# A change to a kernel

A Trainium2 kernel in raw Bass. Each change is traced through the code before it is run; then its result is given, and at the end why.

## The inputs

From the reference program:

~~~python
kernel_name = 'mk_conv_seq_d1_conv_nchw512_04e874'
_drawn_inputs = setup_inputs
def setup_inputs(seed: int = 0):
    np.random.seed(seed)
    _w = jnp.asarray
    def _rec_inputs():
        import jax
        import jax.numpy as jnp
        _gk = jax.random.key(seed)
        x = 7.22e-05 + 1 * jax.random.normal(jax.random.fold_in(_gk, 1), (16, 512, 32, 32), jnp.float32)
        return x
    x = _rec_inputs()
    def _L0_conv_setup():
        import jax, jax.numpy as jnp
        import numpy as np
        NUM_GROUPS = 32
        EPS = 1e-06
        def group_norm(x, gamma, beta):
            B, C, H, W = x.shape
            xg = x.reshape(B, NUM_GROUPS, C // NUM_GROUPS, H, W)
            mean = xg.mean(axis=(2, 3, 4), keepdims=True)
            var = xg.var(axis=(2, 3, 4), keepdims=True)
            xn = ((xg - mean) * jax.lax.rsqrt(var + EPS)).reshape(B, C, H, W)
            return xn * gamma[None, :, None, None] + beta[None, :, None, None]
        def conv1x1(x, w, b):
            return jnp.einsum('bchw,oc->bohw', x, w) + b[None, :, None, None]
        key = jax.random.key(seed)
        B, C, H, W = (16, 512, 32, 32)
        ks = jax.random.split(key, 12)
        s = 1.0 / np.sqrt(C)
        return {'x': jax.random.normal(ks[0], (B, C, H, W), dtype=jnp.float32), 'gn_gamma': jnp.ones((C,), dtype=jnp.float32), 'gn_beta': jnp.zeros((C,), dtype=jnp.float32), 'wq': jax.random.normal(ks[1], (C, C), dtype=jnp.float32) * s, 'bq': jnp.zeros((C,), dtype=jnp.float32), 'wk': jax.random.normal(ks[2], (C, C), dtype=jnp.float32) * s, 'bk': jnp.zeros((C,), dtype=jnp.float32), 'wv': jax.random.normal(ks[3], (C, C), dtype=jnp.float32) * s, 'bv': jnp.zeros((C,), dtype=jnp.float32), 'wp': jax.random.normal(ks[4], (C, C), dtype=jnp.float32) * s, 'bp': jnp.zeros((C,), dtype=jnp.float32)}
    _L0_conv_all = _L0_conv_setup()
    _L0_conv_in = {k: v for k, v in _L0_conv_all.items() if k in ('gn_gamma', 'gn_beta', 'wq', 'bq', 'wk', 'bk', 'wv', 'bv', 'wp', 'bp', )}
    del _L0_conv_all
    return {
        "x": x,
        "L0_conv_gn_gamma": _L0_conv_in["gn_gamma"],
        "L0_conv_gn_beta": _L0_conv_in["gn_beta"],
        "L0_conv_wq": _L0_conv_in["wq"],
        "L0_conv_bq": _L0_conv_in["bq"],
        "L0_conv_wk": _L0_conv_in["wk"],
        "L0_conv_bk": _L0_conv_in["bk"],
        "L0_conv_wv": _L0_conv_in["wv"],
        "L0_conv_bv": _L0_conv_in["bv"],
        "L0_conv_wp": _L0_conv_in["wp"],
        "L0_conv_bp": _L0_conv_in["bp"],
    }
def setup_inputs(seed=0):
    import zlib
    import numpy as np
    out = dict(_drawn_inputs(seed))
    spreads = {'L0_conv_gn_gamma': (1.0, 0.551),
     'L0_conv_gn_beta': (0.0, 0.1),
     'L0_conv_bq': (0.0, 0.8),
     'L0_conv_bk': (0.0, 0.8),
     'L0_conv_bv': (0.0, 0.1),
     'L0_conv_bp': (0.0, 0.1)}
    factors = {}
    for name, (base, spread) in spreads.items():
        noise = np.random.default_rng([zlib.crc32(name.encode()), seed]).standard_normal(out[name].shape)
        drawn = base * np.exp(spread * noise) if base else spread * noise
        out[name] = jnp.asarray(drawn.astype(out[name].dtype))
    for name, factor in factors.items():
        out[name] = (out[name] * factor).astype(out[name].dtype)
    return out
~~~

## The kernel

This version passes the check below. Parts that the changes do not touch are left out, as marked.

~~~python
from contextlib import ExitStack
import numpy as np
import concourse.bass as bass
from concourse import mybir
F32 = mybir.dt.float32
F32R = mybir.dt.float32r
ALU = mybir.AluOpType
ACT = mybir.ActivationFunctionType
AX = mybir.AxisListType
GAMMA, BETA, BQ, BK, BV, BP = range(6)
LEFT = {name: n for n, name in enumerate(("A11", "A12", "A22", "S1", "S2", "S3", "S4"))}
SPLIT = {name: n + 1 for n, name in enumerate(("A22", "S1", "A11", "S3", "S2", "A12", "S4"))}
RAW = {name: n + 1 for n, name in enumerate(("S1", "S3", "S2", "S4"))}
RIGHT = {name: n for n, name in enumerate(("T1", "T3", "T2", "T4"))}
def build(nc, x, wq, wk, wv, wpt, vecs, scratch, out):
    B, C, N = x.shape
    P = 128
    KC = C // P
    KH = KC // 2
    NT = N // P
    HN = N // 2
    HT = NT // 2
    GROUP = C // 32
    EPS = 1e-6
    SCALE = float(C) ** -0.5
    BN_OUT = 6
    Q = 32
    NQ = P // Q
    PAIRS = NT // 2
    GW = HN // 2
    WARM_UP = 5
    STAT_STEPS = 12
    LOWEST = -3.0e38
    def tile_of(n):
        return n // 2 + HT * (n % 2)
    def at_start(b):
        return isinstance(b, int) and b == 0
    ctx = ExitStack()
    with ctx:
        def sb(name, shape, dt=F32):
            return ctx.enter_context(nc.sbuf_tensor(name, shape, dt))
        def sem(name):
            return ctx.enter_context(nc.semaphore(name))
        x_hi = sb("x_hi", [P, KC, N], F32R)
        x_lo = sb("x_lo", [P, KC, N], F32R)
        tv_hi = sb("tv_hi", [P, NT, C], F32R)
        tv_lo = sb("tv_lo", [P, NT, C], F32R)
        g_hi = sb("g_hi", [P, KC, C], F32R)
        g_lo = sb("g_lo", [P, KC, C], F32R)
        m_hi = sb("m_hi", [P, KC, C], F32R)
        m_lo = sb("m_lo", [P, KC, C], F32R)
        with ExitStack() as early:
            w_q, w_k, w_v, w_pt = [early.enter_context(nc.sbuf_tensor(n, [P, KC, C], F32))
                                   for n in ("w_q", "w_k", "w_v", "w_pt")]
            bias_dot = early.enter_context(nc.sbuf_tensor("bias_dot", [P, 3, C], F32))
        up_hi = sb("up_hi", [P, 2, NT * HN], F32R)
        up_lo = sb("up_lo", [P, 2, NT * HN], F32R)
        x_in = sb("x_in", [P, KC, N])
        prob = sb("prob", [P, 2, N])
        blocks_in = sb("blocks_in", [P, 2, N])
        blocks_out = sb("blocks_out", [P, N])
# ... lines 62 to 66 left out
        u_bias = sb("u_bias", [P, KC])
# ... lines 68 to 72 left out
        k_const = sb("k_const", [P, 1])
# ... lines 74 to 93 left out
        row_max = sb("row_max", [P, 2])
# ... lines 95 to 97 left out
        ps = ctx.enter_context(nc.psum_tensor("ps", [P, 8, HN], F32))
# ... lines 99 to 101 left out
        s_wv, s_wpt = sem("s_wv"), sem("s_wpt")
# ... lines 103 to 110 left out
        s_const = sem("s_const")
        s_var_eps = sem("s_var_eps")
        s_rstd = sem("s_rstd")
        s_kdot = sem("s_kdot")
        s_bdot = sem("s_bdot")
        s_g, s_m = sem("s_g"), sem("s_m")
        s_u = sem("s_u")
        s_prod = {n: sem(f"s_prod{n}") for n in range(1, 8)}
        s_v = sem("s_v")
        s_vfree = sem("s_vfree")
        s_o = sem("s_o")
        s_whi = sem("s_whi")
        s_xhi = sem("s_xhi")
        s_thi = sem("s_thi")
        s_w12 = sem("s_w12")
        s_uhi = sem("s_uhi")
        s_s1, s_s12, s_s125 = sem("s_s1"), sem("s_s12"), sem("s_s125")
        s_exp = sem("s_exp")
        s_pthi = sem("s_pthi")
        s_vhi = sem("s_vhi")
        s_wlo = sem("s_wlo")
# ... lines 132 to 135 left out
        s_bias = sem("s_bias")
# ... lines 137 to 140 left out
        s_xlo = sem("s_xlo")
        s_traw = sem("s_traw")
        s_tlo = sem("s_tlo")
        s_raw = sem("s_raw")
        s_ulo = sem("s_ulo")
        s_e11, s_e22, s_e21 = sem("s_e11"), sem("s_e22"), sem("s_e21")
        s_max12 = sem("s_max12")
        s_rmax = sem("s_rmax")
# ... lines 149 to 154 left out
        s_res = sem("s_res")
        block = ctx.enter_context(nc.Block())
        def image_rows(ap, b, chunk):
            return ap[bass.ds(b, 1), chunk * P:(chunk + 1) * P, :].rearrange("a p i -> p (a i)")
# ... lines 159 to 161 left out
        def by_half(ap):
            return ap.rearrange("p (s n) -> p s n", s=2)
        def half_of(buf, n):
            return buf[:, n // 2, n % 2 * HN:(n % 2 + 1) * HN]
        def left_all(operand, name, kk):
            at = (LEFT[name] * KH + kk) * GW
            return operand[:, :, at:at + GW]
        def left_tile(operand, name, kk, p):
            at = (LEFT[name] * KH + kk) * GW + p % 2 * P
            return operand[:, p // 2, at:at + P]
        def right(xs, tvs, name, kk):
            if name in RIGHT:
                return tvs[:, RIGHT[name] * KH + kk, :]
            k, half = int(name[1]) - 1, int(name[2]) - 1
            return xs[:, KH * k + kk, half * HN:(half + 1) * HN]
        def pt_tile(operand, n):
            at = (n // 2 % 2 + 2 * (n % 2)) * P
            keys = operand[:, n // HT, :].rearrange("p (t i) -> p t i", t=NT)[:, :, at:at + P]
            return keys.rearrange("p t (q a) -> p t q a", a=Q)
        def fetched(n):
            return blocks_in[:, n % 2, :].rearrange("p (q t a) -> p t q a", q=NQ, t=NT)
# ... lines 183 to 189 left out
        def res_b(g):
            return half_of(blocks_in, g)
        def key_half(k, half):
            return x_in[:, k, half * HN:(half + 1) * HN]
        def t_raw(name, kk, first):
            n = RIGHT[name] * KH + kk
            if first:
                return half_of(blocks_in if n >= 4 else prob, n % 4)
            return key_half(*{"T1": (kk, 0), "T3": (kk, 1), "T2": (KH + kk, 1), "T4": (KH + kk, 0)}[name])
        def bank_of(p, name):
            return ps[:, p % 2 * 4 + ("E11", "E12", "E21", "E22").index(name), :]
        @block.sync
        def _(sp):
# ... lines 203 to 231 left out
            def body(b, has_next):
                if has_next:
                    sp.wait_ge(s_tlo, 8 * b + 8)
                    if at_start(b):
                        sp.wait_ge(s_dotq, 2)
                    for k in range(KC):
                        sp.dma_start(x_in[:, k, :], image_rows(x, b + 1, k)).then_inc(s_x[k], 16)
                for n in range(NT):
                    if n == NT - 1:
                        load_a(b, 0)
                        load_a(b, 1)
                    spill(b, n)
                    fetch(b, n)
                for g in range(KC):
                    load_b(b, g)
                store_a(b, 0)
                load_a(b, 2)
                store_a(b, 1)
                load_a(b, 3)
                store_a(b, 2)
                store_a(b, 3)
                for g in range(KC):
                    store_b(b, g)
            sp.dma_start(vec[:], vecs).then_inc(s_vec, 16)
            for k in range(KC):
                sp.dma_start(w_q[:, k, :], wq[k * P:(k + 1) * P, :]).then_inc(s_wq[k], 16)
            sp.dma_start(w_pt[:], wpt.rearrange("(k p) c -> p k c", p=P)).then_inc(s_wpt, 16)
            for k in range(0, KC, 2):
                sp.dma_start(x_in[:, k, :], image_rows(x, 0, k)).then_inc(s_x[k], 16)
            body(0, True)
            with nc.sync.Fori(1, B - 1) as b:
                body(b, True)
            body(B - 1, False)
            for g in range(2):
                sp.wait_ge(s_out_a[g], 16 * 2 * B)
            sp.wait_ge(s_out_b, 16 * KC * B)
        @block.gpsimd
        def _(pool):
# ... lines 270 to 285 left out
        def _(pe):
            def three(acc, left_hi, left_lo, right_hi, right_lo, start, stop, adds=False):
                nc.tensor.matmul(acc, left_hi, right_hi, start=start, stop=False, skip_group_check=adds)
                nc.tensor.matmul(acc, left_hi, right_lo, start=False, stop=False, skip_group_check=adds)
                return nc.tensor.matmul(acc, left_lo, right_hi, start=False, stop=stop, skip_group_check=adds)
            def u_turn(b, kk, i):
                if at_start(b):
                    pe.wait_ge(s_wlo, KC * kk + i + 1)
                else:
                    if kk == 0 and i == 0:
                        pe.wait_ge(s_xlo, KC * b + KC)
                    pe.wait_ge(s_res, 2 * KC * b - 2 * KC + KC * kk + i + 1)
                chunk = kk + KH * (i % 2)
                half = (1, 1, 0, 0)[i]
                cols = slice(chunk * P, (chunk + 1) * P)
                pix = slice(half * HN, (half + 1) * HN)
                for k in range(KC):
                    if at_start(b) and kk == 0 and i == 0:
                        pe.wait_ge(s_xlo, k + 1)
                    last = three(ps[:, 4 * kk + i, :], g_hi[:, k, cols], g_lo[:, k, cols], x_hi[:, k, pix],
                                 x_lo[:, k, pix], k == 0, k == KC - 1)
                last.then_inc(s_u, 1)
            def operands(b, p, left=None, rhs=None):
                if p == 0 and left:
                    pe.wait_ge(s_ulo, 14 * b + 7 + SPLIT[left])
                if p == 0 and rhs:
                    pe.wait_ge(s_tlo, 8 * b + KH * RIGHT[rhs] + KH)
# ... lines 313 to 368 left out
            def o_by_key(b, grp):
                pe.wait_ge(s_ptlo, NT * b + HT * grp + HT)
                for j in range(NT):
                    for g in range(KC):
                        last = o_step(grp, g, j)
                        if j == NT - 1:
                            last.then_inc(s_o, 1)
                    if j < NT - 1:
                        last.then_inc(s_vfree, 1)
            def body(b, has_next):
                for kk in range(KH):
                    for i in range(4):
                        u_turn(b, kk, i)
                p1(b, 0)
                p7(b, 0)
                p6(b, 0)
                p2(b, 0)
                p5(b, 0)
                for p in range(1, PAIRS):
                    p1(b, p)
                    p2(b, p)
                    p3(b, p - 1)
                    p6(b, p)
                    p4(b, p - 1)
                    p7(b, p)
                    p5(b, p)
                v_turn(b, 0)
                p3(b, PAIRS - 1)
                v_turn(b, 1)
                p4(b, PAIRS - 1)
                for j in range(2, NT):
                    v_turn(b, j)
                o_by_chunk(b, 0)
                if has_next:
                    o_by_key(b, 1)
                else:
                    o_by_chunk(b, 1)
# ... lines 406 to 418 left out
            for g in range(KC):
                for k in range(KC):
                    last = nc.tensor.matmul(ps[:, 4 + g, :], w_v[:, k, g * P:(g + 1) * P], w_pt[:, k, :],
                                            start=(k == 0), stop=(k == KC - 1))
                last.then_inc(s_m, 1)
            pe.wait_ge(s_wlo, KC)
            body(0, True)
            with nc.tensor.Fori(1, B - 1) as b:
                body(b, True)
            body(B - 1, False)
        @block.scalar
        def _(act):
            def split_left(kk, name, src, bias=None):
                if bias is None:
                    nc.scalar.activation(left_all(up_hi, name, kk), by_half(src), ACT.Copy).then_inc(s_uhi, 1)
# ... lines 434 to 436 left out
            def split_pair(b, kk):
                n = KH * b + kk
                turn = 8 * b + 4 * kk
                bias = [u_bias[:, kk + KH * i:kk + KH * i + 1] for i in range(2)]
                act.wait_ge(s_u, turn + 1)
                nc.scalar.activation(raw_of("W12", kk), ps[:, 4 * kk, :], ACT.Identity, bias=bias[0]).then_inc(s_w12, 1)
                act.wait_ge(s_u, turn + 2)
                split_left(kk, "A22", ps[:, 4 * kk + 1, :], bias[1])
                act.wait_ge(s_raw, 4 * n + RAW["S1"])
                split_left(kk, "S1", raw_of("S1", kk))
                act.wait_ge(s_u, turn + 3)
                split_left(kk, "A11", ps[:, 4 * kk + 2, :], bias[0])
                act.wait_ge(s_raw, 4 * n + RAW["S3"])
                split_left(kk, "S3", raw_of("S3", kk))
                act.wait_ge(s_raw, 4 * n + RAW["S2"])
                split_left(kk, "S2", raw_of("S2", kk))
                act.wait_ge(s_u, turn + 4)
                split_left(kk, "A12", ps[:, 4 * kk + 3, :], bias[1])
                if kk == KH - 1:
                    copy_s1(b, 0)
                act.wait_ge(s_raw, 4 * n + RAW["S4"])
                split_left(kk, "S4", raw_of("S4", kk))
# ... lines 459 to 475 left out
            def exponent(b, n):
                act.wait_ge(s_shift, NT * b + n + 1)
                if n >= 2:
                    act.wait_ge(s_blocks, NT * b + n - 1)
                at = n // 2 % 2 * 4 + n % 2 * 2
                nc.scalar.activation(prob[:, n % 2, :], ps[:, at:at + 2, :].rearrange("p a i -> p (a i)"), ACT.Exp,
                                     bias=neg_shift[:, n % 2:n % 2 + 1],
                                     accum_out=row_sum[:, n % 2:n % 2 + 1]).then_inc(s_exp, 1)
            def split_pt(b, n):
                act.wait_ge(s_fetch, 16 * (NT * b + n + 1))
                act.wait_ge(s_prod[4], PAIRS * b + 2 * (n // HT) + 2)
                nc.scalar.activation(pt_tile(up_hi, n), fetched(n), ACT.Copy).then_inc(s_pthi, 1)
            def split_v(b, j):
                act.wait_ge(s_v, NT * b + j + 1)
                nc.scalar.activation(tv_hi[:, j, :], ps[:, j, :], ACT.Copy).then_inc(s_vhi, 1)
            def split_x(b, k):
                act.wait_ge(s_y, KC * b + k + 1)
                nc.scalar.activation(x_hi[:, k, :], x_in[:, k, :], ACT.Identity,
                                     bias=vec[:, BETA, k:k + 1]).then_inc(s_xhi, 1)
            def split_t(b, name, kk, first=False):
                n = RIGHT[name] * KH + kk
                act.wait_ge(s_traw, 8 * b + n + 1)
                if not first:
                    if n < NT - 1:
                        act.wait_ge(s_vfree, (NT - 1) * b - (NT - 1) + n + 1)
                    else:
                        act.wait_ge(s_o, 2 * KC * b)
                nc.scalar.activation(tv_hi[:, n, :], t_raw(name, kk, first), ACT.Copy).then_inc(s_thi, 1)
            def body(b, has_next):
                for kk in range(KH):
                    split_pair(b, kk)
# ... lines 507 to 531 left out
                split_v(b, 7)
                split_pt(b, 7)
                if has_next:
                    for k in range(KC):
                        split_x(b + 1, k)
                    for name in RIGHT:
                        for kk in range(KH):
                            split_t(b + 1, name, kk)
            for k in range(KC):
                act.dma_start(w_k[:, k, :], wk[k * P:(k + 1) * P, :]).then_inc(s_wk[k], 16)
            for k in range(1, KC, 2):
                act.dma_start(x_in[:, k, :], image_rows(x, 0, k)).then_inc(s_x[k], 16)
            act.dma_start(w_v[:], wv.rearrange("(k p) c -> p k c", p=P)).then_inc(s_wv, 16)
            def split_weight(dst, g, scale, made, bank):
                act.wait_ge(made, g + 1)
                nc.scalar.activation(dst[:, g, :], ps[:, bank + g, :], ACT.Copy, scale=scale).then_inc(s_whi, 1)
# ... lines 548 to 551 left out
                split_x(0, k)
            for g in range(KC):
                split_weight(m_hi, g, 1.0, s_m, 4)
            for name in RIGHT:
                for kk in range(KH):
                    split_t(0, name, kk, first=True)
            act.wait_ge(s_bias, 2)
            act.wait_ge(s_bdot, 3 * KC)
            act.wait_ge(s_tlo, 8)
            body(0, True)
            with nc.scalar.Fori(1, B - 1) as b:
                body(b, True)
            body(B - 1, False)
        @block.vector
        def _(dve):
            def moments(b, k):
                dve.wait_ge(s_x[k], 16 * (b + 1))
                for n in range(2):
                    last = nc.vector.bn_stats(bn[:, k, n * BN_OUT:(n + 1) * BN_OUT], key_half(k, n))
                last.then_inc(s_bn, 1)
# ... lines 572 to 585 left out
            def group_stats(b):
                s = STAT_STEPS * b
                dve.wait_ge(s_bn, KC * b + KC)
                dve.sem_inc(s_met, 1)
                for k in range(KC):
                    last = nc.vector.bn_aggr(means[:, k, :], bn[:, k, :])
                last.then_inc(s_stat, 1)
                group_mean(s + 1, stat, mean)
                dve.wait_ge(s_stat, s + 5)
                nc.vector.tensor_tensor(dev[:], means[:, :, 0], group_means, ALU.subtract).then_inc(s_stat, 1)
                dve.wait_ge(s_stat, s + 6)
                nc.vector.tensor_tensor(sq[:], dev[:], dev[:], ALU.mult).then_inc(s_stat, 1)
                dve.wait_ge(s_stat, s + 7)
                nc.vector.tensor_tensor(ex[:, 0:KC], sq[:], means[:, :, 1], ALU.add).then_inc(s_stat, 1)
                group_mean(s + 8, ex, var)
            def centre(b):
                dve.wait_ge(s_rstd, b + 1)
                nc.vector.tensor_tensor(gain[:], rstd[:], vec[:, GAMMA, :], ALU.mult).then_inc(s_gain, 1)
                dve.wait_ge(s_gain, b + 1)
                for k in range(KC):
                    nc.vector.tensor_scalar(x_in[:, k, :], x_in[:, k, :], mean[:, 2 * k:2 * k + 1], gain[:, k:k + 1],
                                            ALU.subtract, ALU.mult).then_inc(s_y, 1)
            def split_x(b, k):
                dve.wait_ge(s_xhi, KC * b + k + 1)
                nc.vector.scalar_tensor_tensor(out=x_lo[:, k, :], in0=x_in[:, k, :], scalar=vec[:, BETA, k:k + 1],
                                               in1=x_hi[:, k, :].bitcast(F32), op0=ALU.add,
                                               op1=ALU.subtract).then_inc(s_xlo, 1)
            def raw_t(b, kk, name, first=False):
                dst = t_raw(name, kk, first)
                t1, t2 = t_raw("T1", kk, first), t_raw("T2", kk, first)
                beta = vec[:, BETA, KH + kk:KH + kk + 1]
                if name == "T1":
                    nc.vector.tensor_tensor(dst, key_half(kk, 1), key_half(kk, 0), ALU.subtract).then_inc(s_traw, 1)
                    return
                dve.wait_ge(s_traw, 8 * b + {"T3": 1, "T2": 3, "T4": 5}[name] + kk)
                src, scalar, other = {"T3": (key_half(KH + kk, 1), beta_step[:, kk:kk + 1], key_half(kk, 1)),
                                      "T2": (key_half(KH + kk, 1), beta, t1),
                                      "T4": (key_half(KH + kk, 0), beta, t2)}[name]
                nc.vector.scalar_tensor_tensor(out=dst, in0=src, scalar=scalar, in1=other, op0=ALU.add,
                                               op1=ALU.subtract).then_inc(s_traw, 1)
            def split_t(b, name, kk, first=False):
                n = RIGHT[name] * KH + kk
                dve.wait_ge(s_thi, 8 * b + n + 1)
                nc.vector.tensor_tensor(tv_lo[:, n, :], t_raw(name, kk, first), tv_hi[:, n, :].bitcast(F32),
                                        ALU.subtract).then_inc(s_tlo, 1)
            def column_sums(n, src, width, dst):
                nc.vector.tensor_reduce(dot_q[:, 0:width], src.rearrange("p (c r) -> p c r", r=Q), AX.X, ALU.add,
                                        apply_transpose=True).then_inc(s_dotq, 1)
                dve.wait_ge(s_dotq, n + 1)
                for q in range(NQ):
                    last = nc.vector.tensor_copy(dot_4[0:Q, q, 0:width], dot_q[q * Q:(q + 1) * Q, 0:width])
                last.then_inc(s_dot4, 1)
                dve.wait_ge(s_dot4, n + 1)
                nc.vector.tensor_reduce(dot_s[0:Q, 0:width], dot_4[0:Q, :, 0:width].rearrange("p q c -> p c q"), AX.X,
                                        ALU.add).then_inc(s_dots, 1)
                dve.wait_ge(s_dots, n + 1)
                for a in range(NQ):
                    last = nc.vector.tensor_copy(dst[a * Q:(a + 1) * Q, :], dot_s[0:Q, 0:width].rearrange(
                        "p (m a) -> p m a", a=NQ)[:, :, a])
                last.then_inc(s_dot, 1)
# ... lines 646 to 655 left out
            def split_pair(b, kk):
                n = KH * b + kk
                bias = [u_bias[:, kk + KH * i:kk + KH * i + 1] for i in range(2)]
                w22, w11, w21 = [ps[:, 4 * kk + i, :] for i in range(1, 4)]
                if kk == 1 and not at_start(b):
                    dve.wait_ge(s_out_b, 16 * KC * b)
                dve.wait_ge(s_w12, n + 1)
                dve.wait_ge(s_uhi, 7 * n + SPLIT["A22"])
                raw_left("S1", kk, w22, bias[1], "W12", ALU.add, False)
                split_left(kk, "A22", w22, bias[1])
                dve.wait_ge(s_uhi, 7 * n + SPLIT["S1"])
                split_left(kk, "S1", raw_of("S1", kk))
                dve.wait_ge(s_uhi, 7 * n + SPLIT["A11"])
                raw_left("S3", kk, w11, bias[0], "W12", ALU.subtract, False)
                split_left(kk, "A11", w11, bias[0])
                raw_left("S2", kk, w11, bias[0], "S1", ALU.subtract, True)
                dve.wait_ge(s_uhi, 7 * n + SPLIT["S3"])
                split_left(kk, "S3", raw_of("S3", kk))
                dve.wait_ge(s_uhi, 7 * n + SPLIT["S2"])
                split_left(kk, "S2", raw_of("S2", kk))
                dve.wait_ge(s_uhi, 7 * n + SPLIT["A12"])
                split_left(kk, "A12", w21, bias[1])
                raw_left("S4", kk, w21, bias[1], "S2", ALU.subtract, False)
                dve.wait_ge(s_uhi, 7 * n + SPLIT["S4"])
                split_left(kk, "S4", raw_of("S4", kk))
# ... lines 681 to 710 left out
            def shift(n):
                t, at = tile_of(n), n % 2
                nc.vector.scalar_tensor_tensor(out=neg_shift[:, at:at + 1], in0=row_max[:, at:at + 1],
                                               scalar=t_bias[:, t:t + 1], in1=t_bias[:, t:t + 1], op0=ALU.add,
                                               op1=ALU.subtract, reverse1=True).then_inc(s_shift, 1)
# ... lines 716 to 721 left out
            def transpose_blocks(b, n):
                if not (at_start(b) and n == 0):
                    dve.wait_ge(s_spill, 16 * NQ * (NT * b + n))
                dve.wait_ge(s_scaled, NT * b + n + 1)
                nc.vector.transpose(blocks_out[:].rearrange("p (q t a) -> p t q a", q=NQ, t=NT),
                                    prob[:, n % 2, :].rearrange("p (t q a) -> p t q a", q=NQ, a=Q)
                                    ).then_inc(s_blocks, 1)
            def split_pt(b, n):
                dve.wait_ge(s_pthi, NT * b + n + 1)
                nc.vector.tensor_tensor(pt_tile(up_lo, n), fetched(n), pt_tile(up_hi, n).bitcast(F32),
                                        ALU.subtract).then_inc(s_ptlo, 1)
            def split_v(b, j):
                dve.wait_ge(s_vhi, NT * b + j + 1)
                nc.vector.tensor_tensor(tv_lo[:, j, :], ps[:, j, :], tv_hi[:, j, :].bitcast(F32),
                                        ALU.subtract).then_inc(s_vlo, 1)
            def result(b, grp, g):
                dve.wait_ge(s_o, 2 * KC * b + KC * grp + g + 1)
                if grp == 0:
                    dve.wait_ge(s_res_a[g % 2], 16 * (2 * b + g // 2 + 1))
                    rows = res[:, g % 2, :]
                else:
                    dve.wait_ge(s_res_b[g], 16 * (b + 1))
                    rows = res_b(g)
                acc = ps[:, KC * grp + g, :]
                nc.vector.scalar_tensor_tensor(out=rows, in0=acc, scalar=o_bias[:, g:g + 1], in1=rows, op0=ALU.add,
                                               op1=ALU.add).then_inc(s_res, 1)
            def bias_product(which, weight, arrived, column, k, before):
                dve.wait_ge(arrived, 16)
                if k == 0:
                    nc.vector.tensor_scalar(bias_dot[:, which, :], weight[:, 0, :], vec[:, column, 0:1], None,
                                            ALU.mult).then_inc(s_bdot, 1)
                else:
                    dve.wait_ge(s_bdot, before)
                    nc.vector.scalar_tensor_tensor(out=bias_dot[:, which, :], in0=weight[:, k, :],
                                                   scalar=vec[:, column, k:k + 1], in1=bias_dot[:, which, :],
                                                   op0=ALU.mult, op1=ALU.add).then_inc(s_bdot, 1)
            def add_kdot(b, k, dst):
                if k == 0:
                    nc.vector.tensor_scalar(dst, x_in[:, 0, :], k_row[:, 0:1], k_const[:],
                                            ALU.mult, ALU.add).then_inc(s_kdot, 1)
                else:
                    dve.wait_ge(s_kdot, KC * b + k)
                    nc.vector.scalar_tensor_tensor(out=dst, in0=x_in[:, k, :], scalar=k_row[:, k:k + 1], in1=dst,
                                                   op0=ALU.mult, op1=ALU.add).then_inc(s_kdot, 1)
            def image_sums(b, kdot):
                dve.wait_ge(s_kdot, KC * b + KC)
                column_sums(b + 1, kdot, N // Q, t_bias)
            def body(b, has_next):
                for kk in range(KH):
                    split_pair(b, kk)
                if at_start(b):
                    for k in range(KC):
                        add_kdot(0, k, x_in[:, 0, :])
                    image_sums(0, x_in[:, 0, :])
                e11(b, 0)
                for p in range(1, PAIRS):
                    e22(b, p - 1)
# ... lines 779 to 818 left out
                split_pt(b, 7)
                if has_next:
                    group_stats(b + 1)
                result(b, 0, 0)
                if has_next:
                    centre(b + 1)
                result(b, 0, 1)
                if has_next:
                    for k in range(KC):
                        split_x(b + 1, k)
                result(b, 0, 2)
                if has_next:
                    for k in range(KC):
                        add_kdot(b + 1, k, blocks_out[:])
                result(b, 0, 3)
                if has_next:
                    image_sums(b + 1, blocks_out[:])
                    for name in RIGHT:
                        for kk in range(KH):
                            raw_t(b + 1, kk, name)
                    for name in ("T1", "T3", "T2"):
                        for kk in range(KH):
                            split_t(b + 1, name, kk)
                result(b, 1, 0)
                result(b, 1, 1)
                if has_next:
                    for kk in range(KH):
                        split_t(b + 1, "T4", kk)
                result(b, 1, 2)
                result(b, 1, 3)
            def split_weight(dst_hi, dst_lo, g, scale, n, bank):
                dve.wait_ge(s_whi, n + 1)
                nc.vector.scalar_tensor_tensor(out=dst_lo[:, g, :], in0=ps[:, bank + g, :], scalar=scale,
                                               in1=dst_hi[:, g, :].bitcast(F32), op0=ALU.mult,
                                               op1=ALU.subtract).then_inc(s_wlo, 1)
            dve.wait_ge(s_vec, 16)
            for k in range(KC):
                bias_product(0, w_k, s_wk[k], BQ, k, 2 * k - 1)
                bias_product(1, w_q, s_wq[k], BK, k, 2 * k)
            for k in range(KC):
                bias_product(2, w_pt, s_wpt, BV, k, 2 * KC + k)
            dve.wait_ge(s_bdot, 3 * KC)
            column_sums(0, bias_dot[:].rearrange("p w c -> p (w c)"), 3 * C // Q,
# ... lines 862 to 870 left out
            nc.vector.tensor_tensor(k_tmp[:, 1, :], k_row[:], vec[:, BETA, :], ALU.mult).then_inc(s_bias, 1)
            dve.wait_ge(s_bias, 6)
            nc.vector.tensor_reduce(k_sum[:], k_tmp[:], AX.X, ALU.add).then_inc(s_bias, 1)
            dve.wait_ge(s_bias, 7)
            nc.vector.scalar_tensor_tensor(out=k_const[:], in0=k_sum[:, 0:1], scalar=SCALE, in1=k_sum[:, 1:2],
                                           op0=ALU.mult, op1=ALU.add).then_inc(s_bias, 1)
            for k in range(KC):
                moments(0, k)
            dve.wait_ge(s_const, 5)
            group_stats(0)
            for g in range(2):
                split_weight(g_hi, g_lo, g, SCALE, g, 0)
            centre(0)
            for g in range(2, KC):
                split_weight(g_hi, g_lo, g, SCALE, g, 0)
            for k in range(KC):
                split_x(0, k)
            for g in range(KC):
                split_weight(m_hi, m_lo, g, 1.0, KC + g, 4)
            for name in RIGHT:
                for kk in range(KH):
                    raw_t(0, kk, name, first=True)
            for name in RIGHT:
                for kk in range(KH):
                    split_t(0, name, kk, first=True)
            body(0, True)
            with nc.vector.Fori(1, B - 1) as b:
                body(b, True)
            body(B - 1, False)
def kernel(**inputs):
# ... lines 901 to 915 left out
    args = [nc.dram_tensor(n, a.shape, mybir.dt.from_np(a.dtype), kind="ExternalInput").ap() for n, a in arrays.items()]
    out = nc.dram_tensor("out", (b, c, h * w), F32, kind="ExternalOutput").ap()
    scratch = nc.dram_tensor("scratch", (h * w // 128, 4, 32, 4, h * w // 4), F32, kind="Internal").ap()
    build(nc, *args, scratch, out)
    result = run_bass_kernel_spmd(nc, [arrays], core_ids=[0])
    return result.results[0]["out"].reshape(b, c, h, w)
~~~

## The check

Each version is built for the chip and then run in the instruction-level simulator with its race detector on. The run must end, and the outputs must be finite and agree with the reference within bounds. A version can fail by a data race, a semaphore race, a deadlock, NaN or inf, wrong values, a read of memory that it has not written, or a refusal by the build. The simulator fills memory that was never written with NaN and refuses most reads of bytes that still belong to an earlier tile.

## Change 1, to the kernel above

~~~diff
--- before.py
+++ after.py
@@ -114,6 +114,9 @@
         s_kdot = sem("s_kdot")
         s_bdot = sem("s_bdot")
         s_g, s_m = sem("s_g"), sem("s_m")
+        s_u0, s_e0 = sem("s_u0"), sem("s_e0")
+        s_u0hi, s_u0lo = sem("s_u0hi"), sem("s_u0lo")
+        s_max0 = sem("s_max0")
         s_u = sem("s_u")
         s_prod = {n: sem(f"s_prod{n}") for n in range(1, 8)}
         s_v = sem("s_v")
@@ -169,6 +172,15 @@
         def left_tile(operand, name, kk, p):
             at = (LEFT[name] * KH + kk) * GW + p % 2 * P
             return operand[:, p // 2, at:at + P]
+        def first_all(operand, chunk, half):
+            at = (KC * half + chunk) * GW
+            return operand[:, :, at:at + GW]
+        def first_tile(operand, chunk, n):
+            at = (KC * (n % 2) + chunk) * GW + n // 2 % 2 * P
+            return operand[:, n // 2 // 2, at:at + P]
+        def first_banks(n):
+            at = n // 2 % 2 * 4 + n % 2 * 2
+            return ps[:, at:at + 2, :].rearrange("p a i -> p (a i)")
         def right(xs, tvs, name, kk):
             if name in RIGHT:
                 return tvs[:, RIGHT[name] * KH + kk, :]
@@ -191,10 +203,7 @@
             return half_of(blocks_in, g)
         def key_half(k, half):
             return x_in[:, k, half * HN:(half + 1) * HN]
-        def t_raw(name, kk, first):
-            n = RIGHT[name] * KH + kk
-            if first:
-                return half_of(blocks_in if n >= 4 else prob, n % 4)
+        def t_raw(name, kk):
             return key_half(*{"T1": (kk, 0), "T3": (kk, 1), "T2": (KH + kk, 1), "T4": (KH + kk, 0)}[name])
         def bank_of(p, name):
             return ps[:, p % 2 * 4 + ("E11", "E12", "E21", "E22").index(name), :]
@@ -255,9 +264,9 @@
             sp.dma_start(vec[:], vecs).then_inc(s_vec, 16)
             for k in range(KC):
                 sp.dma_start(w_q[:, k, :], wq[k * P:(k + 1) * P, :]).then_inc(s_wq[k], 16)
-            sp.dma_start(w_pt[:], wpt.rearrange("(k p) c -> p k c", p=P)).then_inc(s_wpt, 16)
             for k in range(0, KC, 2):
                 sp.dma_start(x_in[:, k, :], image_rows(x, 0, k)).then_inc(s_x[k], 16)
+            sp.dma_start(w_pt[:], wpt.rearrange("(k p) c -> p k c", p=P)).then_inc(s_wpt, 16)
             body(0, True)
             with nc.sync.Fori(1, B - 1) as b:
                 body(b, True)
@@ -289,19 +298,14 @@
                 nc.tensor.matmul(acc, left_hi, right_lo, start=False, stop=False, skip_group_check=adds)
                 return nc.tensor.matmul(acc, left_lo, right_hi, start=False, stop=stop, skip_group_check=adds)
             def u_turn(b, kk, i):
-                if at_start(b):
-                    pe.wait_ge(s_wlo, KC * kk + i + 1)
-                else:
-                    if kk == 0 and i == 0:
-                        pe.wait_ge(s_xlo, KC * b + KC)
-                    pe.wait_ge(s_res, 2 * KC * b - 2 * KC + KC * kk + i + 1)
+                if kk == 0 and i == 0:
+                    pe.wait_ge(s_xlo, KC * b + KC)
+                pe.wait_ge(s_res, 2 * KC * b - 2 * KC + KC * kk + i + 1)
                 chunk = kk + KH * (i % 2)
                 half = (1, 1, 0, 0)[i]
                 cols = slice(chunk * P, (chunk + 1) * P)
                 pix = slice(half * HN, (half + 1) * HN)
                 for k in range(KC):
-                    if at_start(b) and kk == 0 and i == 0:
-                        pe.wait_ge(s_xlo, k + 1)
                     last = three(ps[:, 4 * kk + i, :], g_hi[:, k, cols], g_lo[:, k, cols], x_hi[:, k, pix],
                                  x_lo[:, k, pix], k == 0, k == KC - 1)
                 last.then_inc(s_u, 1)
@@ -375,6 +379,40 @@
                             last.then_inc(s_o, 1)
                     if j < NT - 1:
                         last.then_inc(s_vfree, 1)
+            def first_u(half, chunk):
+                pe.wait_ge(s_wlo, KC * half + chunk + 1)
+                cols = slice(chunk * P, (chunk + 1) * P)
+                pix = slice(half * HN, (half + 1) * HN)
+                for k in range(KC):
+                    if half == 0 and chunk == 0:
+                        pe.wait_ge(s_xlo, k + 1)
+                    last = three(ps[:, KC * half + chunk, :], g_hi[:, k, cols], g_lo[:, k, cols], x_hi[:, k, pix],
+                                 x_lo[:, k, pix], k == 0, k == KC - 1)
+                last.then_inc(s_u0, 1)
+            def first_scores(n):
+                if n < 4:
+                    pe.wait_ge(s_u0lo, KC * (n % 2) + KC)
+                else:
+                    pe.wait_ge(s_exp, n - 3)
+                for half in range(2):
+                    keys = slice(half * HN, (half + 1) * HN)
+                    for c in range(KC):
+                        last = three(ps[:, n // 2 % 2 * 4 + n % 2 * 2 + half, :], first_tile(up_hi, c, n),
+                                     first_tile(up_lo, c, n), x_hi[:, c, keys], x_lo[:, c, keys], c == 0, c == KC - 1)
+                last.then_inc(s_e0, 1)
+            def first():
+                for half in range(2):
+                    for chunk in range(KC):
+                        first_u(half, chunk)
+                for n in range(NT):
+                    first_scores(n)
+                for j in range(NT):
+                    v_turn(0, j)
+                o_by_chunk(0, 0)
+                o_by_key(0, 1)
+                pe.sem_inc(s_u, 8)
+                for n in s_prod:
+                    pe.sem_inc(s_prod[n], PAIRS)
             def body(b, has_next):
                 for kk in range(KH):
                     for i in range(4):
@@ -422,7 +460,7 @@
                                             start=(k == 0), stop=(k == KC - 1))
                 last.then_inc(s_m, 1)
             pe.wait_ge(s_wlo, KC)
-            body(0, True)
+            first()
             with nc.tensor.Fori(1, B - 1) as b:
                 body(b, True)
             body(B - 1, False)
@@ -483,7 +521,10 @@
                                      accum_out=row_sum[:, n % 2:n % 2 + 1]).then_inc(s_exp, 1)
             def split_pt(b, n):
                 act.wait_ge(s_fetch, 16 * (NT * b + n + 1))
-                act.wait_ge(s_prod[4], PAIRS * b + 2 * (n // HT) + 2)
+                if at_start(b):
+                    act.wait_ge(s_e0, HT * (n // HT) + HT)
+                else:
+                    act.wait_ge(s_prod[4], PAIRS * b + 2 * (n // HT) + 2)
                 nc.scalar.activation(pt_tile(up_hi, n), fetched(n), ACT.Copy).then_inc(s_pthi, 1)
             def split_v(b, j):
                 act.wait_ge(s_v, NT * b + j + 1)
@@ -492,15 +533,49 @@
                 act.wait_ge(s_y, KC * b + k + 1)
                 nc.scalar.activation(x_hi[:, k, :], x_in[:, k, :], ACT.Identity,
                                      bias=vec[:, BETA, k:k + 1]).then_inc(s_xhi, 1)
-            def split_t(b, name, kk, first=False):
+            def split_t(b, name, kk):
                 n = RIGHT[name] * KH + kk
                 act.wait_ge(s_traw, 8 * b + n + 1)
-                if not first:
-                    if n < NT - 1:
-                        act.wait_ge(s_vfree, (NT - 1) * b - (NT - 1) + n + 1)
-                    else:
-                        act.wait_ge(s_o, 2 * KC * b)
-                nc.scalar.activation(tv_hi[:, n, :], t_raw(name, kk, first), ACT.Copy).then_inc(s_thi, 1)
+                if n < NT - 1:
+                    act.wait_ge(s_vfree, (NT - 1) * b - (NT - 1) + n + 1)
+                else:
+                    act.wait_ge(s_o, 2 * KC * b)
+                nc.scalar.activation(tv_hi[:, n, :], t_raw(name, kk), ACT.Copy).then_inc(s_thi, 1)
+            def next_image(b):
+                for k in range(KC):
+                    split_x(b, k)
+                for name in RIGHT:
+                    for kk in range(KH):
+                        split_t(b, name, kk)
+            def first():
+                for half in range(2):
+                    for chunk in range(KC):
+                        act.wait_ge(s_u0, KC * half + chunk + 1)
+                        nc.scalar.activation(first_all(up_hi, chunk, half), by_half(ps[:, KC * half + chunk, :]),
+                                             ACT.Identity, bias=u_bias[:, chunk:chunk + 1]).then_inc(s_u0hi, 1)
+                for n in range(4):
+                    exponent(0, n)
+                split_pt(0, 0)
+                split_pt(0, 1)
+                exponent(0, 4)
+                split_pt(0, 2)
+                exponent(0, 5)
+                split_pt(0, 3)
+                exponent(0, 6)
+                split_v(0, 0)
+                split_pt(0, 4)
+                exponent(0, 7)
+                split_v(0, 1)
+                split_v(0, 2)
+                split_pt(0, 5)
+                split_v(0, 3)
+                split_v(0, 4)
+                split_pt(0, 6)
+                split_v(0, 5)
+                split_v(0, 6)
+                split_v(0, 7)
+                split_pt(0, 7)
+                next_image(1)
             def body(b, has_next):
                 for kk in range(KH):
                     split_pair(b, kk)
@@ -532,11 +607,7 @@
                 split_v(b, 7)
                 split_pt(b, 7)
                 if has_next:
-                    for k in range(KC):
-                        split_x(b + 1, k)
-                    for name in RIGHT:
-                        for kk in range(KH):
-                            split_t(b + 1, name, kk)
+                    next_image(b + 1)
             for k in range(KC):
                 act.dma_start(w_k[:, k, :], wk[k * P:(k + 1) * P, :]).then_inc(s_wk[k], 16)
             for k in range(1, KC, 2):
@@ -552,13 +623,14 @@
                 split_x(0, k)
             for g in range(KC):
                 split_weight(m_hi, g, 1.0, s_m, 4)
-            for name in RIGHT:
-                for kk in range(KH):
-                    split_t(0, name, kk, first=True)
             act.wait_ge(s_bias, 2)
             act.wait_ge(s_bdot, 3 * KC)
-            act.wait_ge(s_tlo, 8)
-            body(0, True)
+            act.sem_inc(s_thi, 8)
+            act.sem_inc(s_w12, KH)
+            act.sem_inc(s_uhi, 14)
+            for copied in (s_s1, s_s12, s_s125):
+                act.sem_inc(copied, PAIRS)
+            first()
             with nc.scalar.Fori(1, B - 1) as b:
                 body(b, True)
             body(B - 1, False)
@@ -610,9 +682,9 @@
                 nc.vector.scalar_tensor_tensor(out=x_lo[:, k, :], in0=x_in[:, k, :], scalar=vec[:, BETA, k:k + 1],
                                                in1=x_hi[:, k, :].bitcast(F32), op0=ALU.add,
                                                op1=ALU.subtract).then_inc(s_xlo, 1)
-            def raw_t(b, kk, name, first=False):
-                dst = t_raw(name, kk, first)
-                t1, t2 = t_raw("T1", kk, first), t_raw("T2", kk, first)
+            def raw_t(b, kk, name):
+                dst = t_raw(name, kk)
+                t1, t2 = t_raw("T1", kk), t_raw("T2", kk)
                 beta = vec[:, BETA, KH + kk:KH + kk + 1]
                 if name == "T1":
                     nc.vector.tensor_tensor(dst, key_half(kk, 1), key_half(kk, 0), ALU.subtract).then_inc(s_traw, 1)
@@ -623,10 +695,10 @@
                                       "T4": (key_half(KH + kk, 0), beta, t2)}[name]
                 nc.vector.scalar_tensor_tensor(out=dst, in0=src, scalar=scalar, in1=other, op0=ALU.add,
                                                op1=ALU.subtract).then_inc(s_traw, 1)
-            def split_t(b, name, kk, first=False):
+            def split_t(b, name, kk):
                 n = RIGHT[name] * KH + kk
                 dve.wait_ge(s_thi, 8 * b + n + 1)
-                nc.vector.tensor_tensor(tv_lo[:, n, :], t_raw(name, kk, first), tv_hi[:, n, :].bitcast(F32),
+                nc.vector.tensor_tensor(tv_lo[:, n, :], t_raw(name, kk), tv_hi[:, n, :].bitcast(F32),
                                         ALU.subtract).then_inc(s_tlo, 1)
             def column_sums(n, src, width, dst):
                 nc.vector.tensor_reduce(dot_q[:, 0:width], src.rearrange("p (c r) -> p c r", r=Q), AX.X, ALU.add,
@@ -766,13 +838,89 @@
             def image_sums(b, kdot):
                 dve.wait_ge(s_kdot, KC * b + KC)
                 column_sums(b + 1, kdot, N // Q, t_bias)
+            def finish(b, has_next):
+                result(b, 0, 0)
+                if has_next:
+                    centre(b + 1)
+                result(b, 0, 1)
+                if has_next:
+                    for k in range(KC):
+                        split_x(b + 1, k)
+                result(b, 0, 2)
+                if has_next:
+                    for k in range(KC):
+                        add_kdot(b + 1, k, blocks_out[:])
+                result(b, 0, 3)
+                if has_next:
+                    image_sums(b + 1, blocks_out[:])
+                    for name in RIGHT:
+                        for kk in range(KH):
+                            raw_t(b + 1, kk, name)
+                    for name in ("T1", "T3", "T2"):
+                        for kk in range(KH):
+                            split_t(b + 1, name, kk)
+                result(b, 1, 0)
+                result(b, 1, 1)
+                if has_next:
+                    for kk in range(KH):
+                        split_t(b + 1, "T4", kk)
+                result(b, 1, 2)
+                result(b, 1, 3)
+            def first_u(half, chunk):
+                turn = KC * half + chunk
+                dve.wait_ge(s_u0hi, turn + 1)
+                nc.vector.scalar_tensor_tensor(out=first_all(up_lo, chunk, half), in0=by_half(ps[:, turn, :]),
+                                               scalar=u_bias[:, chunk:chunk + 1],
+                                               in1=first_all(up_hi, chunk, half).bitcast(F32), op0=ALU.add,
+                                               op1=ALU.subtract).then_inc(s_u0lo, 1)
+            def first_max(n):
+                dve.wait_ge(s_e0, n + 1)
+                nc.vector.tensor_reduce(row_max[:, n % 2:n % 2 + 1], first_banks(n), AX.X, ALU.max).then_inc(s_max0, 1)
+                dve.wait_ge(s_max0, n + 1)
+                shift(n)
+            def first():
+                dve.wait_ge(s_bias, 8)
+                for k in range(KC):
+                    add_kdot(0, k, x_in[:, 0, :])
+                for chunk in range(KC):
+                    first_u(0, chunk)
+                image_sums(0, x_in[:, 0, :])
+                for chunk in range(KC):
+                    first_u(1, chunk)
+                for n in range(NT):
+                    first_max(n)
+                    if n >= 1:
+                        transpose_blocks(0, n - 1)
+                    if n == 4:
+                        split_pt(0, 0)
+                    if n == 5:
+                        split_pt(0, 1)
+                        split_pt(0, 2)
+                    if n == 6:
+                        split_pt(0, 3)
+                    inverse(0, n)
+                split_v(0, 0)
+                transpose_blocks(0, 7)
+                split_v(0, 1)
+                split_pt(0, 4)
+                split_v(0, 2)
+                moments(1, 0)
+                split_v(0, 3)
+                split_pt(0, 5)
+                moments(1, 1)
+                split_v(0, 4)
+                split_v(0, 5)
+                split_pt(0, 6)
+                split_v(0, 6)
+                split_v(0, 7)
+                split_pt(0, 7)
+                moments(1, 2)
+                moments(1, 3)
+                group_stats(1)
+                finish(0, True)
             def body(b, has_next):
                 for kk in range(KH):
                     split_pair(b, kk)
-                if at_start(b):
-                    for k in range(KC):
-                        add_kdot(0, k, x_in[:, 0, :])
-                    image_sums(0, x_in[:, 0, :])
                 e11(b, 0)
                 for p in range(1, PAIRS):
                     e22(b, p - 1)
@@ -819,33 +967,7 @@
                 split_pt(b, 7)
                 if has_next:
                     group_stats(b + 1)
-                result(b, 0, 0)
-                if has_next:
-                    centre(b + 1)
-                result(b, 0, 1)
-                if has_next:
-                    for k in range(KC):
-                        split_x(b + 1, k)
-                result(b, 0, 2)
-                if has_next:
-                    for k in range(KC):
-                        add_kdot(b + 1, k, blocks_out[:])
-                result(b, 0, 3)
-                if has_next:
-                    image_sums(b + 1, blocks_out[:])
-                    for name in RIGHT:
-                        for kk in range(KH):
-                            raw_t(b + 1, kk, name)
-                    for name in ("T1", "T3", "T2"):
-                        for kk in range(KH):
-                            split_t(b + 1, name, kk)
-                result(b, 1, 0)
-                result(b, 1, 1)
-                if has_next:
-                    for kk in range(KH):
-                        split_t(b + 1, "T4", kk)
-                result(b, 1, 2)
-                result(b, 1, 3)
+                finish(b, has_next)
             def split_weight(dst_hi, dst_lo, g, scale, n, bank):
                 dve.wait_ge(s_whi, n + 1)
                 nc.vector.scalar_tensor_tensor(out=dst_lo[:, g, :], in0=ps[:, bank + g, :], scalar=scale,
@@ -855,6 +977,17 @@
             for k in range(KC):
                 bias_product(0, w_k, s_wk[k], BQ, k, 2 * k - 1)
                 bias_product(1, w_q, s_wq[k], BK, k, 2 * k)
+            for k in range(KC):
+                moments(0, k)
+            dve.wait_ge(s_const, 5)
+            group_stats(0)
+            for g in range(2):
+                split_weight(g_hi, g_lo, g, SCALE, g, 0)
+            centre(0)
+            for g in range(2, KC):
+                split_weight(g_hi, g_lo, g, SCALE, g, 0)
+            for k in range(KC):
+                split_x(0, k)
             for k in range(KC):
                 bias_product(2, w_pt, s_wpt, BV, k, 2 * KC + k)
             dve.wait_ge(s_bdot, 3 * KC)
@@ -874,26 +1007,15 @@
             dve.wait_ge(s_bias, 7)
             nc.vector.scalar_tensor_tensor(out=k_const[:], in0=k_sum[:, 0:1], scalar=SCALE, in1=k_sum[:, 1:2],
                                            op0=ALU.mult, op1=ALU.add).then_inc(s_bias, 1)
-            for k in range(KC):
-                moments(0, k)
-            dve.wait_ge(s_const, 5)
-            group_stats(0)
-            for g in range(2):
-                split_weight(g_hi, g_lo, g, SCALE, g, 0)
-            centre(0)
-            for g in range(2, KC):
-                split_weight(g_hi, g_lo, g, SCALE, g, 0)
-            for k in range(KC):
-                split_x(0, k)
             for g in range(KC):
                 split_weight(m_hi, m_lo, g, 1.0, KC + g, 4)
-            for name in RIGHT:
-                for kk in range(KH):
-                    raw_t(0, kk, name, first=True)
-            for name in RIGHT:
-                for kk in range(KH):
-                    split_t(0, name, kk, first=True)
-            body(0, True)
+            dve.sem_inc(s_traw, 8)
+            dve.sem_inc(s_tlo, 8)
+            dve.sem_inc(s_raw, 8)
+            dve.sem_inc(s_ulo, 14)
+            for made in (s_e11, s_e22, s_e21, s_max12, s_rmax):
+                dve.sem_inc(made, PAIRS)
+            first()
             with nc.vector.Fori(1, B - 1) as b:
                 body(b, True)
             body(B - 1, False)
~~~

### Trace

1. Hunks in order.
- New semaphores s_u0, s_e0, s_u0hi, s_u0lo, s_max0.
- New views first_all, first_tile (up_hi/up_lo) and first_banks (ps); t_raw loses its `first` placement in prob/blocks_in.
- Sync: w_pt loads after x_in.
- PE: u_turn loses its at_start branch; new first_u, first_scores, first; sem_inc on s_u and s_prod; body(0) is replaced.
- ACT: split_pt gates on s_e0 for image 0; next_image is factored out; new first; `wait_ge(s_tlo, 8)` removed; sem_inc on s_thi, s_w12, s_uhi, s_s1, s_s12, s_s125.
- DVE: finish is factored out; new first_u, first_max, first; statistics move before the w_pt bias product; the first T splits are gone; sem_inc on s_traw, s_tlo, s_raw, s_ulo, s_e11, s_e22, s_e21, s_max12, s_rmax.

2. Indices. P=128, KC=4, HN=512, GW=256, NT=8. first_all(chunk, half) writes both planes at (4*half+chunk)*256; plane s holds pixels s*256 to s*256+255 of the half. The largest end is 8*256=2048, inside 4096. first_tile(n) reads half n%2, plane n//4, offset (n//2%2)*128. Pixel tile = 4*(n%2)+2*(n//4)+n//2%2: n=0 gives 0, n=3 gives 5, n=7 gives 7. tile_of gives 0, 5, 7. Banks `n//2 % 2 * 4 + n % 2 * 2` equal those in exponent, key halves in order. Query and key indexing agree.

3. Preset counts against one image. s_u 8 (`turn = 8 * b`), s_uhi 14 (7 for each of 2 kk), s_ulo 14, s_w12 2, s_raw 8, and s_thi, s_tlo, s_traw 8: these match the printed thresholds. s_prod[4] uses PAIRS*b, so 4 matches. The per-image counts of s_e11, s_e22, s_e21, s_max12, s_rmax, s_s1, s_s12 and s_s125 sit in left-out functions, so PAIRS for them cannot be verified.

4. Could a preset meet a wait too early, or race with another increment? Every printed b=1 wait exceeds its preset: s_u 9, s_thi 9, s_raw 4*2+1. Each needs a real later increment. A PE sem_inc may fire before earlier matmuls finish, but s_u=9 needs u_turn(1,0,0), behind o_by_key on PE. The Trainium skill states that matmuls start and complete in program order, so up_hi is free by then. The exception is Sync: `sp.wait_ge(s_tlo, 8)` is now met by a bare increment.

5. Is x_in then reloaded while still read? Sync also waits `s_dotq, 2`. column_sums(0) brings 1; image_sums(0) runs column_sums(1), whose reduce brings 2. That reduce waits for s_kdot 4 and follows every DVE reader of x_in; DVE is strict FIFO. ACT's split_x reads finished, since DVE split_x waited on s_xhi up to 4. The s_dotq wait closes it.

6. up_hi overlays the early weights: 32 KiB over w_q to w_pt, with bias_dot under up_lo. ACT's first write comes after `s_bdot, 3 * KC` and after the m splits, which follow s_m and therefore the g and m matmuls. up_lo's writer is DVE, after column_sums(0) consumed bias_dot behind its s_dotq wait. u_bias is read by ACT after the unchanged `s_bias, 2`; DVE holds s_bias 8. Covered.

7. Removed PE waits. first_u waits s_wlo 1..8 for banks 0..7, so each bank's weight split was read, and by 8 both g and m are split. s_xlo k+1 is kept. DVE splits m before first(), so half 1 does not wait on something behind it.

8. PSUM reuse by scores. n=0 waits s_u0lo 4: banks 0,1 are read. n=1 waits 8, so n=2 and n=3 on banks 4..7 are safe although n=2 itself asks only 4. n=4 waits s_exp 1, n=7 waits s_exp 4. exponent follows shift, which follows first_max, so both readers are done. No bank is shared by concurrent engines in the printed lines.

9. P^T over U. pt_tile fills plane n//4. n<4 waits s_e0 4, whose scores read plane 0 only; n>=4 waits 8. DVE's reads of up_hi ended at s_u0lo 8, before score 1. up_lo follows s_pthi.

10. shift reads t_bias with no s_dot wait in first(). Is that a race on DVE? The copies into t_bias precede first_max's reduce; `dve.wait_ge(s_max0, n + 1)` waits for that later DVE instruction. Strict FIFO puts the copies before it, and a semaphore wait separates them from the read. Ordered.

11. Deadlock over the ring of transpose, spill, fetch, split.
- exp 2 needs s_blocks 1, from transpose 0 at DVE n=1. exp 3 needs transpose 1, at n=2.
- transpose 3 at n=4 needs spills 0..2; by the two-slot view, fetch 2 needs split_pt 0, the next DVE operation.
- n=5: transpose 4 needs spill 3, after fetch 2; then ACT's split_pt 1 and split_pt 2 match DVE's order.
- n=7: ACT does split_v 0, split_pt 4, exp 7. split_pt 4 needs fetch 4, released by split_pt 2, and score 7, released by exp 3. Then inverse 7 follows exp 7.
- Tail: transpose 7 needs spill 6, after fetch 5, released by split_pt 3.
No cycle appears; the waits inside spill, fetch, inverse and v_turn are left out.

12. Prologue moves. s_bdot thresholds remain 9, 10, 11 for which=2. x_in now precedes w_pt on Sync, so the earlier statistics are fed. Dropping `s_tlo, 8` on ACT removes a guard of prob, which held the first T tiles; nobody writes T there now. s_const and s_met producers are partly unseen; s_const was already awaited before group_stats.

13. Handoff to image 1. tv_hi: split_t(1) waits s_vfree 1..7, then s_o 8; o_by_key(0,1) gives 7 s_vfree. x_hi is rewritten after centre(1), after result(0,0,0), behind all v_turns on PE. split_v precedes split_pt(0,7), so o_by_key's s_ptlo 8 covers banks 4..7. s_kdot 4+k and s_dotq 3 continue correctly.

14. Weighing. The riskiest new access is the reload of x_in after a bare s_tlo increment, closed by `sp.wait_ge(s_dotq, 2)`. Next is the PAIRS preset of the unprinted counters, where a mismatch would hang or misorder image 1; no printed line suggests one. The forecast is a pass.

Verdict before the run: it passes the check (chance of passing: 82 in 100).

### Result

The version passed the check. It also gave the right result on a Trainium2 chip.

## Why change 1 passed

A near version failed with a data race:

~~~text
RaceCondition: Single-core race (core 0)
READ(k_const) without proper synchronization with prior op WRITE(k_const) which is DVE instruction #66, but this READ is only synchronized with DVE instructions through #65.
Prior Instruction I-3121 : DVE TensorScalarPtr wait:S[s_bias]>=7 out=[dt.float32@k_const_set:[[1, 128], [1, 1]]] in=[dt.float32@k_sum_set:[[2, 128], [1, 1]], 0.04419417382415922, dt.float32@k_sum_set+1:[[2, 128], [1, 1]]] op0=AluOpType.mult reverse0=False op1=AluOpType.add reverse1=False apply_transpose=False is_tensor_scalar_addr=False is_scalar_tensor_tensor=True is_tensor_tensor_scan=False negate_second_output=False  update:S[s_bias]++1
[cut]
~~~

From that version to this one:

~~~diff
--- before.py
+++ after.py
@@ -880,4 +880,5 @@
                 shift(n)
             def first():
+                dve.wait_ge(s_bias, 8)
                 for k in range(KC):
                     add_kdot(0, k, x_in[:, 0, :])
@@ -891,9 +892,11 @@
                     if n >= 1:
                         transpose_blocks(0, n - 1)
+                    if n == 4:
+                        split_pt(0, 0)
                     if n == 5:
-                        split_pt(0, 0)
                         split_pt(0, 1)
-                    if n > 5:
-                        split_pt(0, n - 4)
+                        split_pt(0, 2)
+                    if n == 6:
+                        split_pt(0, 3)
                     inverse(0, n)
                 split_v(0, 0)
~~~

The riskiest read is `k_const[:]` in `add_kdot(0, 0, ...)`. Its writer is the last bias instruction, which waits `s_bias` 7 and increments `s_bias` to 8. In the original kernel `moments(0, k)` and `group_stats(0)` came after that write. Waits such as `dve.wait_ge(s_bn, KC * b + KC)` on later DVE instructions therefore separated the write from `add_kdot`.

Change 1 moves those blocks ahead of the bias chain. Between write and read only the four m splits and the bare `dve.sem_inc` lines remain. Their `dve.wait_ge(s_whi, n + 1)` waits for ScalarE, which has not itself waited for the write by then, so it shows nothing about the write. `dve.wait_ge(s_bias, 8)` at the head of `first()` restores the order.

The near version lacks that line. Its message names the pair's prior side: the write of `k_const` with `wait:S[s_bias]>=7`, DVE #66, the reader being synchronized only through #65. The reader is not printed; `add_kdot(0, 0, ...)` is likely, being the printed reader of `k_const`.

The deciding rule comes from the message: a same-engine read on the Vector engine needs a wait, or an explicit drain, covering the write. The Trainium skill also says program order alone does not make this safe on the Vector engine, but that one intervening DVE operation removed the stale read it measured. Four intervene here, so harm on a chip from the missing wait is doubtful; not run. The diff's other hunk, which moves `split_pt(0, 0)` ahead of `transpose_blocks(0, 4)`, does not touch `k_const` and is not what the message reports; by the reasoning of step 11 the near order would deadlock there.

The trace in hindsight. Step 11 decided most of it, with steps 5 to 9 closing the reuse of banks and buffers. The gap is `k_const`: step 6 says only "DVE holds s_bias 8", in passing under `u_bias`, and no step follows `k_const` from its writer to `add_kdot`, although step 10 asks that question of `t_bias`. The pass settles for the simulator the doubts of step 3, the PAIRS presets, and of step 11, which rested on left-out `spill`, `fetch`, `inverse` and `v_turn` and on the two-slot view that `blocks_in[:, n % 2, :]` suggests. Step 12 leaned on partly unseen producers of `s_const` and `s_met`.

To carry over. When blocks are moved ahead of a write on the same Vector queue, list the waits that went with them and check that a remaining wait on the increment of that write or of a later Vector compute instruction (not a bare `dve.sem_inc`), or an explicit drain, precedes its first read; waits on another engine's unrelated increments do not count.
